# A change to a kernel

A Trainium2 kernel in raw Bass. Each change is traced through the code before it is run; then its result is given, and at the end why.

## The inputs

From the reference program:

~~~python
kernel_name = 'mk_sandwich_d2_jaxref_r8_ec12b3'
~~~

The reference program's inputs, by name, type and shape:

~~~text
L0_attn_x: float32 [4, 512, 256]
L0_attn_rms_w: float32 [256]
L0_attn_wq: float32 [256, 256]
L0_attn_bq: float32 [256]
L0_attn_wk: float32 [256, 256]
L0_attn_bk: float32 [256]
L0_attn_wv: float32 [256, 256]
L0_attn_bv: float32 [256]
L0_attn_wo: float32 [256, 256]
L0_attn_bo: float32 [256]
L0_ffn_Wg: float32 [256, 8]
L0_ffn_w1: float32 [8, 256, 1024]
L0_ffn_w2: float32 [8, 1024, 256]
L1_attn_W_qkv: float32 [768, 256]
L1_attn_W_proj: float32 [256, 256]
L1_ffn_gate_w: float32 [8, 256]
L1_ffn_w_gate: float32 [8, 128, 256]
L1_ffn_w_up: float32 [8, 128, 256]
L1_ffn_w_down: float32 [8, 256, 128]
L1_ffn_sh_gate: float32 [256, 256]
L1_ffn_sh_up: float32 [256, 256]
L1_ffn_sh_down: float32 [256, 256]
L1_ffn_se_gate_w: float32 [1, 256]
~~~

## The kernel

This version passes the check below. Parts that the changes do not touch are left out, as marked.

~~~python
from contextlib import ExitStack
import numpy as np
import concourse.bass as bass
from concourse import mybir
F32 = mybir.dt.float32
BF16 = mybir.dt.bfloat16
F32R = mybir.dt.float32r
I32 = mybir.dt.int32
U32 = mybir.dt.uint32
ALU = mybir.AluOpType
ACT = mybir.ActivationFunctionType
AX_X = mybir.AxisListType.X
P = 128
BATCH, SEQ, D = 4, 512, 256
HEADS, HD = 16, 16
KC = D // P
TPB = SEQ // P
TILES = BATCH * TPB
# ... lines 19 to 26 left out
CLEAR = TPB
E0, FF, CAP = 8, 1024, 640
FC = FF // P
CT = CAP // P
SLOTS = E0 * CAP
# ... lines 32 to 36 left out
def keep_busy(nc, ps, ident, cols, count):
    for _ in range(count):
        nc.tensor.matmul(ps[:, 0:SEQ], ident[:, :], cols, start=True, stop=True)
# ... lines 40 to 42 left out
class Joining:
    def __init__(self, nc, ctx, keep, tag, then_stats=True, shift=None):
        self.nc, self.keep, self.then_stats, self.shift = nc, keep, then_stats, shift
        sb = lambda n, shape: ctx.enter_context(nc.sbuf_tensor(f"{tag}_{n}", shape, F32))
        sem = lambda n: ctx.enter_context(nc.semaphore(f"{tag}_{n}"))
# ... lines 48 to 51 left out
        self.gate, self.minus_half = keep["gate"], keep["minus_half"]
# ... lines 53 to 73 left out
        sub = self.keep["sub"]
# ... lines 75 to 93 left out
        x, sub = self.keep["x"], self.keep["sub"]
# ... lines 95 to 128 left out
STACKS = 3
EARLY = {"qk": [P, KC, 4, P], "rms_w": [P, KC], "bias": [P, 4], "rot1": [P, SEQ], "rot2": [P, SEQ]}
SECOND = {"v": [P, KC, D], "bias_v": [P, KC], "bias_o": [P, D], "o": [P, KC, D], "g": [P, KC, E0]}
DEEP = 2 * TPB
# ... lines 133 to 177 left out
        T = (b - 1) * GROUPS
# ... lines 179 to 192 left out
        T = (b + 1) * GROUPS
# ... lines 194 to 197 left out
    last = BATCH - 1
    first = [("yt", 0, 0), ("yt", 0, 1)] + [("pr", 0, j) for j in project_order(rope)]
    values = [("v", 0, 0), ("v", 0, 1)]
    first = first + values if rope else first[:4] + values + first[4:]
# ... lines 202 to 220 left out
        T, at = start[name]
# ... lines 222 to 225 left out
def attention_phase(nc, keep, w, layer, route, w1=None, w2=None, early=None, stacks=None, wide=None, first=None):
    wide = wide or []
    rope = layer == 0
    scale = 2 * float(HD) ** -0.5 if rope else float(D) ** -0.5
    DIMS = HD // 2 if rope else HD
    PER_TILE = LEAD // (3 * DIMS)
    Q_TILES = HPG // PER_TILE
    TILE_HEADS = P // DIMS
    PT = 2 * HEADS // TILE_HEADS
    x, sub, mean, rstd, rin = keep["x"], keep["sub"], keep["mean"], keep["rstd"], keep["rin"]
    ident, identb, mask_q, minus_half = keep["ident"], keep["identb"], keep["mask_q"], keep["minus_half"]
# ... lines 237 to 240 left out
    with ExitStack() as ctx:
        def sb(name, shape, dt=F32):
            return ctx.enter_context(nc.sbuf_tensor(f"a{layer}_{name}", shape, dt))
        def psum(name, shape, dt=F32):
            return ctx.enter_context(nc.psum_tensor(f"a{layer}_{name}", shape, dt))
        def sem(name):
            held_sems.append(nc.alloc_semaphore(name=f"a{layer}_{name}"))
            return held_sems[-1]
# ... lines 249 to 292 left out
        gates, get_at = route["gates"], route["get_at"]
        if rope:
# ... lines 295 to 304 left out
            before, ones = sb("before", [P, P], BF16), sb("ones", [P, P], BF16)
            picked, rank, fits = sb("picked", [P, 2, TILES, E0]), sb("rank", [P, 2, TILES]), sb("fits", [P, 2, TILES])
            slot, far, put_at = sb("slot", [P, 2, TILES]), sb("far", [P, 2, TILES]), first["put_at"]
            slot_both, slot_e0 = sb("slot_both", [P, 2, TPB]), sb("slot_e0", [P, TPB])
            spare = [k[:, :, :].rearrange("p k n -> p (k n)") for k in k_st]
            chip_rows = [[[spare[b][:, (k * TPB + i) * D:(k * TPB + i + 1) * D] for i in range(TPB)] for k in range(2)]
                         for b in range(2)]
# ... lines 312 to 318 stand in the diff
            n_chain, n_var_ready, n_root = [[sem(f"{n}{i}") for i in range(2)] for n in ("n_chain", "n_var_ready", "n_root")]
            N_TILES = (slice(TPB, 2 * TPB), slice(2 * TPB, TILES))
# ... lines 321 to 323 left out
            slots_ready, scattered = sem("slots_ready"), first["scattered"]
        else:
            rows2 = [sb(f"rows2_{i}", [P, 2, D]) for i in range(DEEP)]
            c_stats, c_moments = sb("c_stats", [P, TPB, 6]), sb("c_moments", [P, 2, TPB, 2])
            c_var, c_inv = sb("c_var", [P, 2, TPB]), sb("c_inv", [P, TPB])
            gathered = [sem(f"gathered{i}") for i in range(DEEP)]
            scaled_done, summed, c_joined = sem("scaled_done"), sem("summed"), sem("c_joined")
            c_stats_done, c_moments_done, c_var_ready, c_root = [
                [sem(f"{n}{i}") for i in range(2)] for n in ("c_stats_done", "c_moments_done", "c_var_ready", "c_root")]
# ... lines 333 to 345 left out
        def tile(a, n):
            return a[:, n, :]
# ... lines 348 to 351 left out
        def _(sp):
# ... lines 353 to 370 left out
            def load_stacks(t):
# ... lines 372 to 376 left out
                for which in range(2):
                    if g % SHARED == 0:
                        sp.wait_ge(pieces_out[which], 16 * b * PT + 32 * (g // SHARED + 1))
                    for h in range(HPG):
                        tile_no, at = divmod(g * HPG + h, TILE_HEADS)
                        rows = slice(h % PER_TILE * 3 * DIMS, (h % PER_TILE + 1) * 3 * DIMS)
                        dst = (q_st[t % STACKS][rows, h // PER_TILE, :], k_st[t % STACKS][rows, h, :])[which]
                        src = scratch[b % 2, which * (PT // 2) + tile_no].rearrange("r (d h) s -> r d h s", h=TILE_HEADS)
                        sp.dma_start(dst.bitcast(F32), src[:, :, at, :].rearrange("r d s -> (r d) s"))\
                          .then_inc(first_keys[h] if t == 0 and which == 1 else stacked[t % STACKS], 16)
# ... lines 387 to 393 stand in the diff
            if wide:
                load_wide(0)
# ... lines 396 to 400 left out
            for t in range(1, STACKS):
                load_stacks(t)
            for T in range(STEPS):
# ... lines 404 to 411 stand in the diff
                    sp.dma_start(w2["raw"][:, :, :], w["w2"][0].rearrange("(c p) d -> p c d", p=P)).then_inc(second_in, 16)
                if g in (1, 2) and b + 1 < BATCH:
                    for at in range(PT):
                        if (at == PT - 1) == (g == 2):
                            store_pieces(b + 1, at)
# ... lines 417 to 422 stand in the diff
                  .then_inc(keep["first_rows"], 16)
        @block.gpsimd
        def _(pool):
            def normalise(b, i):
                n = b * TPB + i
                if i == 0 and rope:
                    pool.wait_ge(n_chain[min(b, 2) - 1], 3)
                    pool.wait_ge(n_root[min(b, 2) - 1], 1)
# ... lines 431 to 437 stand in the diff
                pool.wait_ge(exps, t * PROBS + (4, 8, 8, 10)[n])
                blocks = (probs[:, 0:4, 0:P], probs[:, 4:8, 0:P], probs[:, 4:8, 3 * P:SEQ],
                          probs[:, 8:10, :].rearrange("p k (h n) -> p (k h) n", h=2)[:, :, 0:P])[n]
                nc.gpsimd.affine_select(out=blocks, in_=blocks, compare_op=ALU.is_ge, fill=0.0, base=0,
                                        pattern=[[0, HPG], [1, P]], channel_multiplier=-1).then_inc(masked, 1)
# ... lines 443 to 488 left out
            def scatter(n, choices=(0, 1)):
# ... lines 490 to 492 left out
                for k in choices:
                    nc.gpsimd.indirect_dma_start(
                        out=w["dispatched"][:, :], out_offset=bass.IndirectOffsetOnAxis(ap=put_at[:, k, n:n + 1], axis=0),
                        in_=sub[:, n, :], in_offset=None, bounds_check=SLOTS - 1, oob_is_err=False).then_inc(scattered, 16)
            def slot_columns():
                emptied(pool, ("out", 2, 1))
                nc.gpsimd.iota(columns.rearrange("p (t n) -> p t n", t=CT), [[1, CT], [CT, P]], base=0, channel_multiplier=0,
                               allow_small_or_imprecise_dtypes=True).then_inc(columns_ready, 1)
            def rows_lower(b, i):
                pool.wait_ge(rows_hi, (b - 2) * TPB + i + 1)
# ... lines 503 to 512 stand in the diff
                        bounds_check=SLOTS - 1, oob_is_err=False).then_inc(gathered[n % DEEP], 16)
# ... lines 514 to 518 left out
            if rope:
# ... lines 520 to 527 left out
                first_root(0, 1)
                first_root(1, 1)
# ... lines 530 to 538 stand in the diff
                    gather(n)
                combine_root(0, 1)
# ... lines 541 to 604 left out
        def _(act):
# ... lines 606 to 671 left out
            def rows_upper(i):
                act.wait_ge(ry_ready, 2 * TPB + i + 1)
                nc.scalar.copy(chip_rows[0][0][i], tile(sub, 2 * TPB + i)).then_inc(rows_hi, 1)
            def rows_of_last(i):
                n = (BATCH - 1) * TPB + i
                act.wait_ge(bias_ready, 1)
                nc.scalar.activation(chip_rows[1][0][i], tile(x, n), ACT.Identity, bias=row_bias[:, i:i + 1],
                                     scale=rstd[:, n:n + 1]).then_inc(rows_hi, 1)
# ... lines 680 to 686 stand in the diff
                kind, b, n = name
                if kind == "yt":
                    y_evac(b, n)
                elif kind == "rt":
# ... lines 691 to 705 left out
            def clear_stack(i):
                nc.scalar.copy(k_st[i][0:LEAD, :, :],
                               keep["level"][0:LEAD, 0:1].unsqueeze(1).to_broadcast([LEAD, HPG, SEQ])).then_inc(cleared_rows, 1)
                put_ones(i)
# ... lines 710 to 712 left out
            def clear_values(count):
# ... lines 714 to 717 left out
                for b in range(2):
                    last = nc.scalar.copy(v[:, b, :, :, HD:HD + 1].rearrange("p i h c -> p i (h c)"),
                                          level(1, v[:, b, :, :, HD:HD + 1].rearrange("p i h c -> p i (h c)")))
                last.then_inc(v_ready, 1)
            if not rope:
# ... lines 723 to 730 stand in the diff
                y_evac(0, c)
            if rope:
                put_ones(1)
                clear_stack(2)
# ... lines 735 to 740 left out
            for i in range(2):
                v_evac(0, i)
# ... lines 743 to 748 stand in the diff
                b, g = divmod(T, GROUPS)
                for s in range(MAXES):
# ... lines 751 to 755 left out
                    if prob_at(T, s):
# ... lines 757 to 760 left out
                        nc.scalar.activation(probs[:, k, :], ps_b[k % B_BANKS][:, :], ACT.Exp,
                                             scale=scale).then_inc(exps, 1)
# ... lines 763 to 806 left out
        def _(pe):
# ... lines 808 to 944 left out
            def first_of_memory():
                pe.wait_ge(keep["first_rows"], 16)
                for c in range(KC):
                    for t in range(CT):
                        for a, z in ((t * P, min(t * P + P, HALF)), (max(t * P, HALF), t * P + P)):
                            if a < z:
# ... lines 951 to 957 stand in the diff
                    pe.wait_ge(hot_e0, 2 * n + half + 1)
                    for c in range(KC):
                        for k, ready in ((0, rows_hi), (1, rows_lo)):
# ... lines 961 to 967 stand in the diff
                pe.wait_ge(weights_in, 16 * 3)
# ... lines 969 to 993 left out
            turn_identity(nc, ps_b[1], ident, 30 if rope else 14)
            def late_turns(T, s):
# ... lines 996 to 1002 stand in the diff
                    if T < STEPS:
                        if s == 0:
                            if not rope and T < STACKS:
# ... lines 1006 to 1032 left out
            for name in FINAL:
                if rope and name in FINAL_TURNS:
                    if name == ("ot", BATCH - 1, 0):
                        pe.wait_ge(exps, STEPS * PROBS)
# ... lines 1037 to 1047 stand in the diff
        def _(dve):
            def first_rows():
                for i in range(TPB):
                    nc.vector.tensor_scalar(tile(sub, i), tile(x, i), mean[:, i:i + 1], (rin if rope else rstd)[:, i:i + 1],
                                            ALU.subtract, ALU.mult).then_inc(y_first, 1)
# ... lines 1053 to 1169 left out
            def after(ins):
                links[0] += 1
                ins.then_inc(chain, 1)
                dve.wait_ge(chain, links[0])
# ... lines 1174 to 1246 left out
            def weigh(b):
                at = slice(b * TPB, (b + 1) * TPB)
                dve.wait_ge(exp_done, (b + 1) * TPB)
                after(nc.vector.tensor_reduce(total[:, at], expd[:, at, 0:E0], AX_X, ALU.add))
                after(nc.vector.reciprocal(inv_total[:, at], total[:, at]))
                nc.vector.tensor_tensor(gates[:, 0, at], expd[:, at, E0], inv_total[:, at], ALU.mult)
                after(nc.vector.tensor_tensor(gates[:, 1, at], expd[:, at, E0 + 1], inv_total[:, at], ALU.mult))
# ... lines 1254 to 1259 stand in the diff
                        dve.wait_ge(keep["x_loaded"][n // TPB], 16)
                    last = nc.vector.bn_stats(n_stats[:, n, :], tile(x, n))
                return last
            def first_variance(r):
# ... lines 1264 to 1269 left out
                nc.vector.tensor_scalar(n_rms[:, at], n_moments[:, at, 1], 1.0 + EPS, EPS * EPS, ALU.mult,
                                        ALU.add).then_inc(n_var_ready[r], 1)
                nc.vector.tensor_scalar(n_var[:, at], n_moments[:, at, 1], EPS, None, ALU.add).then_inc(n_var_ready[r], 1)
                nc.vector.tensor_copy(mean[:, at], n_moments[:, at, 0]).then_inc(n_chain[r], 1)
# ... lines 1274 to 1280 stand in the diff
                nc.vector.scalar_tensor_tensor(tile(sub, n), rows2[n % DEEP][:, 1, :], gates[:, 1, n:n + 1],
                                               rows2[n % DEEP][:, 0, :], ALU.mult, ALU.add).then_inc(summed, 1)
                dve.wait_ge(summed, n + 1)
                nc.vector.bn_stats(c_stats[:, i, :], tile(sub, n)).then_inc(c_stats_done[0], 1)
            def combine_variance(which, b):
                dve.wait_ge(c_stats_done[which], (b + 1) * TPB)
                for i in range(TPB):
                    last = nc.vector.bn_aggr(c_moments[:, which, i, :], c_stats[:, i, :])
                last.then_inc(c_moments_done[which], 1)
                dve.wait_ge(c_moments_done[which], b + 1)
                if which == 1:
                    nc.vector.tensor_copy(mean[:, b * TPB:(b + 1) * TPB], c_moments[:, 1, :, 0])
                nc.vector.tensor_scalar(c_var[:, which, :], c_moments[:, which, :, 1], EPS, None,
                                        ALU.add).then_inc(c_var_ready[which], 1)
# ... lines 1295 to 1323 left out
            if rope:
# ... lines 1325 to 1335 left out
                turn_first()
                lower_first()
# ... lines 1338 to 1347 stand in the diff
                    combine_stats(0, i)
                combine_variance(1, 0)
# ... lines 1350 to 1366 left out
            for T in range(STEPS + 2):
                b, g = divmod(T, GROUPS)
                for s in range(MAXES):
# ... lines 1370 to 1404 left out
                        choose_at((T - 13) // 2 + (T == 14))
                    if rope and (T, s) in ((13, 8), (16, 2), (17, 10)):
# ... lines 1407 to 1412 stand in the diff
                        if (T, s) == (2, 0):
                            combine_sum(2, 3)
# ... lines 1415 to 1463 left out
def setup_phase(nc, keep, x_in, early, stacks, w):
    x, ident, identb = keep["x"], keep["ident"], keep["identb"]
    with ExitStack() as ctx:
        filled, built = ctx.enter_context(nc.semaphore("filled")), ctx.enter_context(nc.semaphore("built"))
# ... lines 1468 to 1509 left out
def norm_phase(nc, keep, stacks, x_in, early, w):
    x, mean, rstd, rin = keep["x"], keep["mean"], keep["rstd"], keep["rin"]
    lo, hi = 0, TPB
    with ExitStack() as ctx:
        def sb(n, shape, dt=F32):
            return ctx.enter_context(nc.sbuf_tensor(f"norm_{n}", shape, dt))
        def sem(n):
            return ctx.enter_context(nc.semaphore(f"norm_{n}"))
# ... lines 1518 to 1555 left out
            def after(ins):
                done[0] += 1
                ins.then_inc(chain, 1)
                dve.wait_ge(chain, done[0])
# ... lines 1560 to 1572 left out
def keep_all(nc, ctx):
    def sb(name, shape, dt=F32):
        return ctx.enter_context(nc.sbuf_tensor(f"kept_{name}", shape, dt))
    return {"x": sb("x", [P, XT, D]), "sub": sb("sub", [P, XT, D]), "mean": sb("mean", [P, XT]),
# ... lines 1577 to 1579 left out
            "gate": ctx.enter_context(nc.semaphore("gate"))}
# ... lines 1581 to 1586 left out
    return (np.where(even, cos, sin).astype(np.float32), np.where(even, -sin, cos).astype(np.float32))
def head_columns(a, dims, heads):
# ... lines 1589 to 1595 stand in the diff
    U_FILLS, T_FILLS, O_FILLS = 2 * FC, -(-KC * CT // 4), CT
    U_BANKS, T_BANKS, O_BANKS = 4, 2, 2
    W2_AT = 5
    with ExitStack() as ctx:
        def sb(n, shape, dt=F32):
            return ctx.enter_context(nc.sbuf_tensor(f"exp_{n}", shape, dt))
        def sem(n):
            return ctx.enter_context(nc.semaphore(f"exp_{n}"))
        def banks(n, count):
            return [ctx.enter_context(nc.psum_tensor(f"exp_ps_{n}{i}", [P, SEQ], F32)) for i in range(count)]
        rows = [w1["rows"], sb("rows1", [P, CT, D])]
        x_t = [sb(f"x_t_{n}", [P, KC * CAP], F32R) for n in ("hi", "lo")]
        h = [sb(f"h_{n}", [P, FC, CAP], F32R) for n in ("hi", "lo")]
# ... lines 1609 to 1614 stand in the diff
        u_full, u_hi, u_free = sem("u_full"), sem("u_hi"), sem("u_free")
        t_full, t_hi, t_free = sem("t_full"), sem("t_hi"), sem("t_free")
        o_full, o_free = sem("o_full"), sem("o_free")
        w1_hi_ready, w2_hi_ready = sem("w1_hi_ready"), sem("w2_hi_ready")
        w1_ready, w2_ready = sem("w1_ready"), sem("w2_ready")
        gate = keep["gate"]
        dispatched, results = w["dispatched"], w["results"]
# ... lines 1622 to 1638 left out
        def _(sp):
            for p in range(PAIR):
                sp.sem_inc(stored[p], 16)
            sp.sem_inc(w2_in, 16)
# ... lines 1643 to 1648 stand in the diff
            with sp.Fori(0, E0 // PAIR - 1) as it:
                for p in range(PAIR):
                    e = it * PAIR + p
# ... lines 1652 to 1658 left out
            sp.wait_ge(w2_ready, E0 - 1)
            load_weights(sp, "w2", w2, w2_in, E0 - 1)
# ... lines 1661 to 1666 stand in the diff
                sp.dma_start(results[(E0 - 1) * CAP:E0 * CAP, :].rearrange("(p t) d -> p (t d)", t=CT)[:, cols],
                             out[PAIR - 1][:, cols]).then_inc(stored[PAIR - 1], 16)
            sp.wait_ge(stored[0], 16 * (E0 // PAIR + 1))
            sp.wait_ge(stored[PAIR - 1], 16 * (E0 // PAIR + O_FILLS))
# ... lines 1671 to 1676 stand in the diff
                    nc.gpsimd.indirect_dma_start(
                        out=dispatched[:, :], out_offset=bass.IndirectOffsetOnAxis(ap=first["put_at"][:, k, n:n + 1], axis=0),
                        in_=keep["sub"][:, n, :], in_offset=None, bounds_check=SLOTS - 1,
                        oob_is_err=False).then_inc(first["scattered"], 16)
            def lower(of, hi_ready, count, ready):
                held(pool, gate, hi_ready, count)
                nc.gpsimd.tensor_tensor(of["lo"][:, :, :], of["raw"][:, :, :], of["hi"][:, :, :].bitcast(F32),
                                        ALU.subtract).then_inc(ready, 1)
            with pool.Fori(0, E0 // PAIR) as it:
# ... lines 1686 to 1691 stand in the diff
                src, dst = t_block(n)
                act.wait_ge(t_full, fills(it, p, T_FILLS, n + 1))
                nc.scalar.copy(x_t[0][:, dst], ps_t[(p * T_FILLS + n) % T_BANKS][:, src]).then_inc(t_hi, 1)
            def upper(of, loaded, count, ready):
                act.wait_ge(loaded, count)
                nc.scalar.copy(of["hi"][:, :, :], of["raw"][:, :, :]).then_inc(ready, 1)
# ... lines 1698 to 1700 left out
            with act.Fori(0, E0 // PAIR) as it:
                for p in range(PAIR):
                    for n in range(U_FILLS):
                        f, half = divmod(n, 2)
                        act.wait_ge(u_full, fills(it, p, U_FILLS, n + 1))
                        nc.scalar.activation(h[0][:, f, half * HALF:(half + 1) * HALF],
                                             ps_u[n % U_BANKS][:, 0:HALF], ACT.Relu).then_inc(u_hi, 1)
                        if n == W2_AT:
                            upper(w2, w2_in, it * 32 + 16 * (p + 1), w2_hi_ready)
                    t_upper(it, p + 1, 0)
# ... lines 1711 to 1716 stand in the diff
            dve.sem_inc(t_free, T_BANKS)
            dve.sem_inc(o_free, O_BANKS)
            def t_lower(it, p, n):
                src, dst = t_block(n)
                dve.wait_ge(t_hi, fills(it, p, T_FILLS, n + 1))
# ... lines 1722 to 1737 left out
            with dve.Fori(0, E0 // PAIR) as it:
                for p in range(PAIR):
                    for n in range(U_FILLS):
                        f, half = divmod(n, 2)
                        cols = slice(half * HALF, (half + 1) * HALF)
                        dve.wait_ge(u_hi, fills(it, p, U_FILLS, n + 1))
# ... lines 1744 to 1753 stand in the diff
                pe.wait_ge(t_free, fills(it, p, T_FILLS, fill + 1))
                bank = ps_t[(p * T_FILLS + fill) % T_BANKS]
                for n in range(4 * fill, min(4 * fill + 4, KC * CT)):
# ... lines 1757 to 1772 left out
            def outputs(it, p, t):
# ... lines 1774 to 1778 left out
                for f in range(FC):
                    if t == 0:
                        pe.wait_ge(u_free, fills(it, p, U_FILLS, U_BANKS + 2 * f + 1))
                    nc.tensor.matmul(bank[:, :], h[0][:, f, rows_at], w2["both"][:, f, :, :].rearrange("p k d -> p (k d)"),
                                     start=(f == 0), stop=False, skip_group_check=True)
                    last = nc.tensor.matmul(bank[:, 0:D], h[1][:, f, rows_at], w2["hi"][:, f, :], start=False,
# ... lines 1785 to 1791 stand in the diff
                    pe.wait_ge(w1_ready, it * PAIR + (p + 1))
                    hidden(it, p)
                    pe.wait_ge(w2_ready, it * PAIR + (p + 1))
                    for t in range(CT):
                        outputs(it, p, t)
                        if t == 0:
# ... lines 1798 to 1803 stand in the diff
    NR = NE + NE % 2
    LO_AT = 16
# ... lines 1806 to 1808 left out
    with ExitStack() as ctx:
        def sb(n, shape, dt=F32):
            return ctx.enter_context(nc.sbuf_tensor(f"dense_{n}", shape, dt))
        def psum(n, shape, dt=F32):
            return ctx.enter_context(nc.psum_tensor(f"dense_{n}", shape, dt))
        def sem(n):
            return ctx.enter_context(nc.semaphore(f"dense_{n}"))
# ... lines 1816 to 1832 left out
        ps_g, ps_u, ps_x, ps_t = [psum(f"ps_{n}", [P, SEQ]) for n in "guxt"]
# ... lines 1834 to 1837 left out
        y_ready, y_hi, t_full, t_free = sem("y_ready"), sem("y_hi"), sem("t_full"), sem("t_free")
# ... lines 1839 to 1841 left out
        down_done, out_done, stored, gate = sem("down_done"), sem("out_done"), sem("stored"), keep["gate"]
# ... lines 1843 to 2093 left out
            def after(ins, b, c):
                ins.then_inc(chain, 1)
                dve.wait_ge(chain, c if b == 0 else CHAIN_0 + (b - 1) * CHAIN_N + c)
# ... lines 2097 to 2226 left out
def program(nc, io, out):
    with ExitStack() as ctx:
        keep = keep_all(nc, ctx)
        scratch = [nc.dram_tensor(f"scratch{i}", (2, n, 3, P, SEQ), F32, kind="Internal").ap() for i, n in enumerate((2, 4))]
        dispatched = nc.dram_tensor("dispatched", ((E0 + 1) * CAP, D), F32, kind="Internal").ap()
        results = nc.dram_tensor("results", (SLOTS, D), F32, kind="Internal").ap()
        mix_rows = nc.dram_tensor("mix_rows", (BATCH, E1 + 1, SEQ), F32, kind="Internal").ap()
        keep["cleared"] = ctx.enter_context(nc.semaphore("cleared"))
        keep["x_loaded"] = [ctx.enter_context(nc.semaphore(f"x_loaded{b}")) for b in range(BATCH)]
        keep["early_in"] = {n: ctx.enter_context(nc.semaphore(f"early_{n}")) for n in EARLY | SECOND}
        keep["first_rows"] = ctx.enter_context(nc.semaphore("first_rows"))
        keep["table_in"] = ctx.enter_context(nc.semaphore("table_in"))
        route = {"gates": ctx.enter_context(nc.sbuf_tensor("gates", [P, 2, TILES], F32)),
                 "get_at": ctx.enter_context(nc.sbuf_tensor("get_at", [P, 2, TILES], U32))}
# ... lines 2241 to 2247 stand in the diff
            w2 = {"raw": moe.enter_context(nc.sbuf_tensor("w2_raw", [P, FC, D], F32))}
            experts = {n[3:]: a for n, a in io.items() if n.startswith("m0_")} | {"dispatched": dispatched,
                                                                                 "results": results}
            first = {n[3:]: a for n, a in io.items() if n.startswith("a0_")} | experts | {"scratch": scratch[0]}
            with ExitStack() as soon:
                early = {n: soon.enter_context(nc.sbuf_tensor(f"early_{n}", shape, F32))
                         for n, shape in (EARLY | SECOND).items()}
                stacks = stack_buffers(lambda n, shape, dt=F32: soon.enter_context(nc.sbuf_tensor(f"a0_{n}", shape, dt)), True)
                setup_phase(nc, keep, io["x"], early, stacks, first)
                norm_phase(nc, keep, stacks, io["x"], early, first)
# ... lines 2258 to 2264 stand in the diff
                        | {"scratch": scratch[1], "results": results}, 1, route, wide=wide)
        dense_phase(nc, keep, {n[3:]: a for n, a in io.items() if n.startswith("m1_")} | {"mix_rows": mix_rows}, wide, out)
# ... lines 2267 to 2290 left out
def kernel(**inputs):
# ... lines 2292 to 2295 left out
    io = {n[3:]: nc.dram_tensor(n, v.shape, mybir.dt.from_np(v.dtype), kind="ExternalInput").ap()
# ... lines 2297 to 2300 left out
~~~

## The check

Each version is built for the chip and then run in the instruction-level simulator with its race detector on. The run must end, and the outputs must be finite and agree with the reference within bounds. A version can fail by a data race, a semaphore race, a deadlock, NaN or inf, wrong values, a read of memory that it has not written, or a refusal by the build. The simulator fills memory that was never written with NaN and refuses most reads of bytes that still belong to an earlier tile. The race detector takes semaphore waits and drains, with what follows from them, as order. Queue order serves between TensorE's matmuls and transposes, except in the row-tile case below; on another engine it does not order a compute instruction's write after an earlier compute instruction's read, whatever the distance. It also counts as data races, when nothing orders them, two engines on one PSUM bank and 32-partition quadrant, reads included; two matmuls from different row tiles of one tiling mode into one bank and quadrant; and two Pool instructions in which different Q7 cores both read or both write the same 16 partitions, the cores being counted from each operand's start partition. A wait on an engine's compute instruction covers its earlier compute instructions. Most reads of SBUF or PSUM bytes last written under another tensor's name are refused, padding included.

## Change 1, to the kernel above

~~~diff
--- before.py
+++ after.py
@@ -312,7 +312,7 @@
             HALF = CAP // 2
             halves = [spare[2][:, m * HALF:(m + 1) * HALF] for m in range(6)]
             halves += [a[:, 0:HALF] for a in hi + lo] + [a[:, 0, 0:HALF] for a in q_st[0:2]]
-            row_bias = sb("row_bias", [P, TPB])
+            row_bias, last_gate = sb("row_bias", [P, TPB]), sb("last_gate", [P, 2, TPB])
             columns = resid[0][:, :, :].rearrange("p i d -> p (i d)")[:, 0:CAP]
             columns_ready, hot_e0, rows_hi, rows_lo = sem("columns_ready"), sem("hot_e0"), sem("rows_hi"), sem("rows_lo")
             bias_ready, tile_added = sem("bias_ready"), sem("tile_added")
@@ -387,7 +387,8 @@
             def clear_slots(first, last):
                 for m in range(first, last):
                     e, at = divmod(m, 2)
-                    slots = w["dispatched"][e * CAP:(e + 1) * CAP, :].rearrange("(p t) d -> p t d", t=CT)
+                    rows = w["dispatched"][e * CAP:(e + 1) * CAP, :] if e <= E0 else w["results"][(E0 - 1) * CAP:E0 * CAP, :]
+                    slots = rows.rearrange("(p t) d -> p t d", t=CT)
                     a, n = at * CLEAR, min(CLEAR, CT - at * CLEAR)
                     sp.dma_start(slots[:, a:a + n, :], sub[:, TILES - CLEAR:TILES - CLEAR + n, :])\
                       .then_inc(keep["cleared"], 16)
@@ -404,8 +405,8 @@
                 b, g = divmod(T, GROUPS)
                 if STACKS <= T + 1 < STEPS:
                     load_stacks(T + 1)
-                if rope and T < 6:
-                    clear_slots(3 * T, 3 * T + 3)
+                if rope and T < 7:
+                    clear_slots(3 * T, min(3 * T + 3, 2 * (E0 + 2)))
                 if rope and T == 9:
                     sp.dma_start(w1["raw"][:, :, :], w["w1"][0].rearrange("(c p) f -> p c f", p=P)).then_inc(first_in, 16)
                 if rope and T == 12:
@@ -417,6 +418,8 @@
                 if wide and g == 3 and b + 1 < BATCH:
                     load_wide(b + 1)
             if rope:
+                sp.wait_ge(first["slots_in"], 1)
+                sp.dma_start(first["list"], first["slots"][:, :]).then_inc(first["slots_out"], 16)
                 sp.wait_ge(second_in, 16)
                 sp.wait_ge(scattered, 16 * 2 * 2 * TPB)
                 sp.dma_start(w1["rows"][:, :, :], w["dispatched"][0:CAP, :].rearrange("(p t) d -> p t d", t=CT))\
@@ -431,7 +434,7 @@
                 elif i == 0:
                     pool.wait_ge(c_root[1], b + 1)
                 if b == BATCH - 1 and i == 0 and rope:
-                    pool.wait_ge(keep["cleared"], 16 * (E0 + 1) * -(-CT // CLEAR))
+                    pool.wait_ge(keep["cleared"], 16 * (E0 + 2) * -(-CT // CLEAR))
                 nc.gpsimd.tensor_scalar(tile(sub, n), tile(x, n), mean[:, n:n + 1],
                                         (rin if rope else rstd)[:, n:n + 1], ALU.subtract, ALU.mult).then_inc(y_ready, 1)
             def causal(t, n):
@@ -503,10 +506,10 @@
                 pool.wait_ge(ry_ready, b * TPB + i + 1)
                 nc.gpsimd.tensor_tensor(chip_rows[b - 2][1][i], tile(sub, b * TPB + i), chip_rows[b - 2][0][i].bitcast(F32),
                                         ALU.subtract).then_inc(rows_lo, 1)
-            def gather(n):
+            def gather(n, choices=(0, 1)):
                 if n >= DEEP:
                     pool.wait_ge(summed, n - DEEP + 1)
-                for k in range(2):
+                for k in choices:
                     nc.gpsimd.indirect_dma_start(
                         out=rows2[n % DEEP][:, k, :], out_offset=None, in_=w["results"][:, :],
                         in_offset=bass.IndirectOffsetOnAxis(ap=get_at[:, k, n:n + 1], axis=0),
@@ -530,9 +533,9 @@
                 route_tables()
                 pool.wait_ge(keep["early_in"]["bias_o"], 16)
             else:
-                for n in range(TPB + 1):
-                    gather(n)
+                gather(TPB, (0,))
                 combine_root(0, 0)
+                gather(TPB, (1,))
                 gather(TPB + 1)
                 combine_root(1, 0)
                 for n in range(TPB + 2, 2 * TPB):
@@ -680,7 +683,7 @@
                 nc.scalar.activation(tile(sub, n), tile(x, n), ACT.Identity, bias=row_bias[:, i:i + 1],
                                      scale=rstd[:, n:n + 1]).then_inc(ry_ready, 1)
             def combine_scale(n):
-                act.wait_ge(gathered[n % DEEP], 32 * (n // DEEP + 1))
+                act.wait_ge(gathered[n % DEEP], 32 * ((n - TPB) // DEEP + 1))
                 nc.scalar.activation(rows2[n % DEEP][:, 0, :], rows2[n % DEEP][:, 0, :], ACT.Identity,
                                      scale=gates[:, 0, n:n + 1]).then_inc(scaled_done, 1)
             def evac(name):
@@ -723,8 +726,6 @@
                 clear_stack(0)
                 nc.scalar.copy(nm[:, :, 0:LEAD], level(0, nm[:, :, 0:LEAD])).then_inc(v_zeroed, 1)
                 clear_values(2 * TPB + 1)
-                for i in range(1, STACKS):
-                    clear_stack(i)
             if rope:
                 act.wait_ge(keep["early_in"]["rms_w"], 16)
             for c in range(KC):
@@ -743,6 +744,8 @@
             if not rope:
                 for j in ORDER[2:4]:
                     upper_evac(0, j)
+                for i in range(1, STACKS):
+                    clear_stack(i)
             else:
                 act.wait_ge(keep["early_in"]["bias_v"], 16)
             for T in range(STEPS + 2):
@@ -951,7 +954,7 @@
                                 half = a // HALF
                                 nc.tensor.matmul(first["banks"][2 * c + half][:, a - half * HALF:z - half * HALF],
                                                  w1["rows"][:, t, c * P:(c + 1) * P], ident[:, a - t * P:z - t * P],
-                                                 start=(a == half * HALF), stop=False, skip_group_check=True)
+                                                 start=False, stop=False, skip_group_check=True)
             def first_of_chip(b, i):
                 for half in range(2):
                     n = (b - 2) * TPB + i
@@ -961,7 +964,7 @@
                             pe.wait_ge(ready, n + 1)
                             last = nc.tensor.matmul(first["banks"][2 * c + half][:, 0:HALF],
                                                     chip_rows[b - 2][k][i][:, c * P:(c + 1) * P],
-                                                    halves[(2 * n + half) % len(halves)], start=False,
+                                                    halves[(2 * n + half) % len(halves)], start=(n == 0 and k == 0),
                                                     stop=(n == 2 * TPB - 1 and k == 1), skip_group_check=True)
                 last.then_inc(tile_added, 1)
             if not rope:
@@ -996,7 +999,7 @@
                 if rope and T == STEPS and LAG <= s:
                     pe.wait_ge(a_free, STEPS * MAXES)
                     turn_identity(nc, ps_a[0], ident, 2)
-            FINAL_TURNS = {("ot", BATCH - 1, 0): 1, ("rk", 2, 0): 1, ("rt", BATCH - 1, 0): 3, ("lg", BATCH - 1, 0): 1}
+            FINAL_TURNS = {("ot", BATCH - 1, 0): 1, ("rk", 2, 0): 1, ("rt", BATCH - 1, 0): 1}
             TURNS = {(12, 9): 2, (12, 10): 2, (13, 0): 2, (13, 8): 2, (13, 9): 2, (15, 9): 3, (15, 10): 3}
             for T in range(STEPS + 2):
                 for s in range(MAXES):
@@ -1037,11 +1040,14 @@
                     keep_busy(nc, ps_b[1], ident, mask_f[:, :], FINAL_TURNS[name])
                 if rope and name == ("rk", BATCH - 1, 0):
                     first_of_memory()
-                    first_of_chip(2, 0)
                 fill_whole(name)
+                if rope and name == ("out", BATCH - 1, 1):
+                    for i in range(2):
+                        first_of_chip(2, i)
+                if rope and name == ("rt", BATCH - 1, 1):
+                    first_of_chip(2, 2)
             if rope:
-                for i in range(1, TPB):
-                    first_of_chip(2, i)
+                first_of_chip(2, TPB - 1)
                 for i in range(TPB):
                     first_of_chip(3, i)
         @block.vector
@@ -1254,6 +1260,14 @@
                 after(nc.vector.tensor_tensor(gates[:, :, at], gates[:, :, at], fits[:, :, at], ALU.mult))
                 after(nc.vector.tensor_tensor(slot[:, :, at], slot[:, :, at], fits[:, :, at], ALU.mult))
                 after(nc.vector.tensor_copy(get_at[:, :, at], slot[:, :, at]))
+            def last_expert_of_first():
+                at = slice(0, TPB)
+                nc.vector.tensor_tensor(first["slots"][:, :], slot[:, 0, at], slot[:, 1, at], ALU.max).then_inc(first["slots_in"], 1)
+                for k in range(2):
+                    last = nc.vector.scalar_tensor_tensor(last_gate[:, k, :], slot[:, k, at], float((E0 - 1) * CAP),
+                                                          gates[:, k, at], ALU.is_ge, ALU.mult)
+                after(last)
+                after(nc.vector.tensor_tensor(first["gate"][:, :], last_gate[:, 0, :], last_gate[:, 1, :], ALU.add))
             def first_stats(n0, n1):
                 for n in range(n0, n1):
                     if n % TPB == 0:
@@ -1274,7 +1288,7 @@
             def combine_sum(b, i):
                 n = b * TPB + i
                 if b < 2:
-                    dve.wait_ge(gathered[n % DEEP], 32 * (n // DEEP + 1))
+                    dve.wait_ge(gathered[n % DEEP], 32 * ((n - TPB) // DEEP + 1))
                     nc.vector.tensor_scalar(rows2[n % DEEP][:, 0, :], rows2[n % DEEP][:, 0, :], gates[:, 0, n:n + 1], None,
                                             ALU.mult).then_inc(scaled_done, 1)
                 dve.wait_ge(scaled_done, n + 1)
@@ -1338,10 +1352,12 @@
                 first_stats(3 * TPB, TILES).then_inc(n_chain[1], 1)
                 first_variance(1)
             else:
+                for i in range(TPB):
+                    nc.vector.bn_stats(c_stats[:, i, :], tile(sub, i)).then_inc(c_stats_done[0], 1)
+                combine_variance(0, 0)
+                dve.sem_inc(scaled_done, TPB)
+                dve.sem_inc(summed, TPB)
                 small_constants()
-                for i in range(TPB):
-                    combine_sum(0, i)
-                combine_variance(0, 0)
                 for i in range(TPB):
                     combine_join(0, i)
                 for i in range(TPB):
@@ -1407,6 +1423,8 @@
                         count((T - 13) // 2)
                     if rope and (T, s) in ((16, 3), (17, 5)):
                         weigh(T - 16)
+                    if rope and (T, s) == (16, 3):
+                        last_expert_of_first()
                     if not rope and T < 8:
                         if T == 1 and s in (5, 7, 9):
                             combine_sum(2, (s - 5) // 2)
@@ -1589,7 +1607,7 @@
     return a.reshape(a.shape[0], HEADS, HD)[:, heads][:, :, dims].transpose(0, 2, 1).reshape(a.shape[0], P)
 def chunked(a):
     return np.ascontiguousarray(np.moveaxis(a.reshape(a.shape[0] // P, P, *a.shape[1:]), 0, 1))
-def expert_phase(nc, keep, w, w1, w2, first):
+def expert_phase(nc, keep, w, w1, w2, first, route):
     ident = keep["ident"]
     PAIR = 2
     HALF = CAP // 2
@@ -1609,6 +1627,15 @@
         out = [sb(f"out{i}", [P, CT * D]) for i in range(PAIR)]
         ps_u, ps_t, ps_o = first["banks"], banks("t", T_BANKS), banks("o", O_BANKS)
         first_hi, first_lo = sem("first_hi"), sem("first_lo")
+        sub, gates, get_at = keep["sub"], route["gates"], route["get_at"]
+        slot_rows, slot_ids, slot_hot = sb("slot_rows", [P, SEQ]), sb("slot_ids", [P, CT]), sb("slot_hot", [P, CT, SEQ], F32R)
+        slot_rows_in, ids_ready, hots_done = sem("slot_rows_in"), sem("ids_ready"), sem("hots_done")
+        near_rows, near_scaled, near_sums, near_done = sem("near_rows"), sem("near_scaled"), sem("near_sums"), sem("near_done")
+        last_hi, last_lo, end_lo, picked_full = sem("last_hi"), sem("last_lo"), sem("end_lo"), sem("picked_full")
+        def last_part(k, t):
+            return x_t[k][:, t * D:(t + 1) * D]
+        def picked(i):
+            return ps_u[i][:, 0:D]
         FIRST = (0, 2, 1, 3)
         rows_in, stored = [[sem(f"{n}{i}") for i in range(PAIR)] for n in ("rows_in", "stored")]
         w1_in, w2_in = sem("w1_in"), sem("w2_in")
@@ -1643,6 +1670,9 @@
             sp.wait_ge(keep["first_rows"], 16)
             sp.sem_inc(rows_in[0], 16)
             load_weights(sp, "w1", w1, w1_in, 1)
+            sp.wait_ge(first["slots_out"], 16)
+            sp.dma_start(slot_rows[:, :], first["list"].rearrange("p n -> (p n)").unsqueeze(0).to_broadcast([P, SEQ]))\
+              .then_inc(slot_rows_in, 16)
             sp.wait_ge(first["scattered"], 16 * 2 * TILES)
             load_rows(sp, 1, 1)
             load_rows(sp, 2, 0)
@@ -1661,6 +1691,7 @@
             sp.wait_ge(w1_ready, E0)
             sp.sem_inc(w1_in, 16)
             store(sp, E0 // PAIR - 1, 0)
+            sp.wait_ge(near_rows, 16 * 2 * TPB)
             for n in range(O_FILLS):
                 cols = slice(n * D, (n + 1) * D)
                 sp.wait_ge(o_free, E0 * O_FILLS - O_FILLS + n + 1 + O_BANKS)
@@ -1671,6 +1702,8 @@
         @block.gpsimd
         def _(pool):
             pool.sem_inc(w1_ready, 1)
+            nc.gpsimd.iota(slot_ids[:, :], [[1, CT]], base=(E0 - 1) * CAP, channel_multiplier=CT,
+                           allow_small_or_imprecise_dtypes=True).then_inc(ids_ready, 1)
             pool.wait_ge(u_full, 2)
             for n in range(LATE, TILES):
                 for k in range(2):
@@ -1686,6 +1719,19 @@
                 for p in range(PAIR):
                     lower(w2, w2_hi_ready, it * PAIR + (p + 1), w2_ready)
                     lower(w1, w1_hi_ready, it * PAIR + (p + 1), w1_ready)
+            pool.wait_ge(stored[0], 16 * (E0 // PAIR + 1))
+            pool.wait_ge(stored[1], 16 * (E0 // PAIR))
+            pool.wait_ge(first["scattered"], 16 * 2 * TILES)
+            for n in range(TPB):
+                for k in range(2):
+                    nc.gpsimd.indirect_dma_start(
+                        out=sub[:, k * TPB + n, :], out_offset=None, in_=results[:, :],
+                        in_offset=bass.IndirectOffsetOnAxis(ap=get_at[:, k, n:n + 1], axis=0),
+                        bounds_check=SLOTS - 1, oob_is_err=False).then_inc(near_rows, 16)
+            for t in range(CT - 1):
+                pool.wait_ge(last_hi, t + 1)
+                nc.gpsimd.tensor_tensor(last_part(1, t), out[PAIR - 1][:, t * D:(t + 1) * D], last_part(0, t).bitcast(F32),
+                                        ALU.subtract).then_inc(last_lo, 1)
         @block.scalar
         def _(act):
             def t_upper(it, p, n):
@@ -1711,6 +1757,15 @@
                     upper(w1, w1_in, it * 32 + 16 * (p + 1), w1_hi_ready)
                     for n in range(1, T_FILLS):
                         t_upper(it, p + 1, n)
+            act.wait_ge(t_free, E0 * T_FILLS + T_FILLS + T_BANKS)
+            for t in range(CT):
+                act.wait_ge(o_free, (E0 - 1) * O_FILLS + t + 1 + O_BANKS)
+                nc.scalar.copy(last_part(0, t), out[PAIR - 1][:, t * D:(t + 1) * D]).then_inc(last_hi, 1)
+                if t == CT - 2:
+                    act.wait_ge(near_rows, 16 * 2 * TPB)
+                    for n in range(TPB):
+                        nc.scalar.activation(sub[:, n, :], sub[:, n, :], ACT.Identity, scale=gates[:, 0, n:n + 1])\
+                            .then_inc(near_scaled, 1)
         @block.vector
         def _(dve):
             dve.sem_inc(u_free, U_BANKS)
@@ -1744,10 +1799,29 @@
                         nc.vector.scalar_tensor_tensor(h[1][:, f, cols], ps_u[n % U_BANKS][:, 0:HALF], 0.0,
                                                        h[0][:, f, cols].bitcast(F32), ALU.max,
                                                        ALU.subtract).then_inc(u_free, 1)
+                        if p == 1 and n % 3 == 0 and n // 3 < CT:
+                            if n == 0:
+                                dve.wait_ge(slot_rows_in, 16)
+                                dve.wait_ge(ids_ready, 1)
+                            nc.vector.tensor_scalar(slot_hot[:, n // 3, :].rearrange("q (i p) -> q i p", i=TPB),
+                                                    slot_rows[:, :].rearrange("q (p i) -> q i p", i=TPB), slot_ids[:, n // 3:n // 3 + 1], None,
+                                                    ALU.is_equal).then_inc(hots_done, 1)
                     for n in range(O_FILLS):
                         if n < T_FILLS:
                             t_lower(it, p + 1, n)
                         out_copy(it, p, n)
+            dve.wait_ge(last_hi, CT)
+            nc.vector.tensor_tensor(last_part(1, CT - 1), out[PAIR - 1][:, (CT - 1) * D:CT * D],
+                                    last_part(0, CT - 1).bitcast(F32), ALU.subtract).then_inc(end_lo, 1)
+            for n in range(TPB):
+                dve.wait_ge(near_scaled, n + 1)
+                nc.vector.scalar_tensor_tensor(sub[:, n, :], sub[:, TPB + n, :], gates[:, 1, n:n + 1], sub[:, n, :], ALU.mult,
+                                               ALU.add).then_inc(near_sums, 1)
+            dve.wait_ge(near_sums, TPB)
+            for n in range(TPB):
+                dve.wait_ge(picked_full, n + 1)
+                nc.vector.scalar_tensor_tensor(sub[:, n, :], picked(n), first["gate"][:, n:n + 1], sub[:, n, :], ALU.mult,
+                                               ALU.add).then_inc(near_done, 1)
         @block.tensor
         def _(pe):
             def transposes(it, p, fill):
@@ -1785,7 +1859,7 @@
                                             stop=(f == FC - 1), skip_group_check=True)
                 last.then_inc(o_full, 1)
             pe.sem_inc(t_full, T_FILLS)
-            keep_busy(nc, ps_o[0], ident, keep["x"][:, 0:2, :].rearrange("p a d -> p (a d)"), 2)
+            keep_busy(nc, ps_o[0], ident, keep["x"][:, 0:2, :].rearrange("p a d -> p (a d)"), 1)
             with pe.Fori(0, E0 // PAIR) as it:
                 for p in range(PAIR):
                     pe.wait_ge(t_free, fills(it, p, T_FILLS, T_FILLS + T_BANKS))
@@ -1798,6 +1872,21 @@
                             pe.wait_ge(rows_in[1 - p], it * 16 + 16 * (1 + p))
                         if t < T_FILLS:
                             transposes(it, p + 1, t)
+            pe.wait_ge(u_free, E0 * U_FILLS + U_BANKS)
+            pe.wait_ge(hots_done, CT * (E0 // PAIR))
+            for t in range(CT):
+                pe.wait_ge(last_hi, t + 1)
+                if t < CT - 1:
+                    pe.wait_ge(last_lo, t + 1)
+                else:
+                    pe.wait_ge(end_lo, 1)
+                for i in range(TPB):
+                    for k in range(2):
+                        last = nc.tensor.matmul(picked(i), slot_hot[:, t, i * P:(i + 1) * P], last_part(k, t),
+                                                start=(t == 0 and k == 0), stop=(t == CT - 1 and k == 1),
+                                                skip_group_check=True)
+                    if t == CT - 1:
+                        last.then_inc(picked_full, 1)
 def dense_phase(nc, keep, w, wide, out):
     x, sub, mean, rstd, ident = keep["x"], keep["sub"], keep["mean"], keep["rstd"], keep["ident"]
     NE = E1 + 1
@@ -2241,7 +2330,12 @@
         with ExitStack() as moe:
             first_expert = {"banks": [moe.enter_context(nc.psum_tensor(f"shared{i}", [P, SEQ], F32)) for i in range(4)],
                             "put_at": moe.enter_context(nc.sbuf_tensor("put_at", [P, 2, TILES], U32)),
-                            "scattered": moe.enter_context(nc.semaphore("scattered"))}
+                            "scattered": moe.enter_context(nc.semaphore("scattered")),
+                            "slots": moe.enter_context(nc.sbuf_tensor("last_slots", [P, TPB], F32)),
+                            "gate": moe.enter_context(nc.sbuf_tensor("last_gate", [P, TPB], F32)),
+                            "slots_in": moe.enter_context(nc.semaphore("last_slots_in")),
+                            "slots_out": moe.enter_context(nc.semaphore("last_slots_out")),
+                            "list": nc.dram_tensor("last_list", (P, TPB), F32, kind="Internal").ap()}
             w1 = {part: moe.enter_context(nc.sbuf_tensor(f"w1_{part}", [P, KC, FF], F32 if part == "raw" else F32R))
                   for part in ("raw", "hi", "lo")}
             w1["rows"] = moe.enter_context(nc.sbuf_tensor("exp_rows0", [P, CT, D], F32))
@@ -2258,7 +2352,7 @@
                 attention_phase(nc, keep, first, 0, route, w1, w2, early, stacks, first=first_expert)
             w2["both"] = moe.enter_context(nc.sbuf_tensor("w2_both", [P, FC, 2, D], F32R))
             w2 |= {"hi": w2["both"][:, :, 0, :], "lo": w2["both"][:, :, 1, :]}
-            expert_phase(nc, keep, experts, w1, w2, first_expert)
+            expert_phase(nc, keep, experts, w1, w2, first_expert, route)
         wide = [(io[f"m1_{n}"], *(ctx.enter_context(nc.sbuf_tensor(f"w_{n}_{part}", [P, KC, HB * H1], F32R))
                                   for part in ("hi", "lo"))) for n in ("gate", "up")]
         attention_phase(nc, keep, {n[3:]: a for n, a in io.items() if n.startswith("a1_")}
~~~

### Trace

1. Hunks in order.
- Attention, layer 0: new `last_gate`.
- `clear_slots` also covers the `results` rows of expert 7 and runs for `T < 7`. The `cleared` target becomes 16*10*2.
- SP writes `first["list"]` after `slots_in`.
- `gather` takes `choices`, and layer 1 gathers only from tile 4. The `gathered` targets use `n - TPB`.
- ACT stack clears move later.
- PE: `start` moves from `first_of_memory` to `first_of_chip` (n=0, k=0). The chip calls move earlier in FINAL, and fewer `keep_busy` fillers remain.
- DVE: `last_expert_of_first`. Layer 1 takes its stats straight from `sub` and adds 4 to `scaled_done` and `summed`.
- Expert phase: slot ids, one-hots, gathers into `sub` 0..7, and a selection matmul in `ps_u`. `program` allocates the new names.

2. Clears. CT=5 and CLEAR=4 give two DMAs per region. T=0..5 does m=0..17, and T=6 does `18..min(21, 20)`, so 20 DMAs give 320. The target is 16*10*2=320. For m=18,19, e=9 > 8 selects `results[(E0-1)*CAP:E0*CAP]`, with `t` 0..3 then 4, so every row is covered. Is the zero source overwritten first? Pool waits on `cleared` before normalising batch 3, which starts with tile 12, the first tile of the source. At T=6 the clear is issued before the piece stores of that step. The exact pool step of batch 3 is left out, but its pieces are for steps 12 on. Closed as far as printed.

3. Slots and gate. `weigh(0)` ends with `after(...)` on gates, slot and get_at, so the reads in `last_expert_of_first` are ordered. Overflowed choices hold slot 0 and gate 0. If one choice is expert 7, its slot is >= 4480 and exceeds that of any other expert, so `max` picks it. `after(last)` covers both k writes before the add. SP waits `slots_in` >= 1, writes the list, and increments `slots_out` by 16. DVE reaches (16,3) inside its step loop. The PE wait on `first_rows` is in FINAL, after its loop, so the added SP wait forms no printed cycle.

4. Indices of the selection. The list is flat p*4+i, broadcast to every partition and viewed "q (p i) -> q i p". `slot_ids[q,t]` = 4480 + 5q + t. `out[1]` is stored as "(p t) d", so partition q, block t is slot 4480+5q+t. With lhsT `slot_hot[:, t, i*P:(i+1)*P]`, the output partition is the token and the contraction is q. This matches. The hot writes happen at n=0,3,6,9,12 with p=1 over 4 trips, 20 increments. PE waits CT*4=20. Rewrites in later trips are separated by the `u_free`/`u_full`/`u_hi` circuit through PE and ACT.

5. Near gathers. `stored[0]`: 16 initial plus experts 0,2,4,6 = 80, target 16*5=80. `stored[1]`: 16 plus experts 1,3,5 = 64, target 64. Expert 7 stores only after `near_rows` >= 128, and 8 gathers give 128. Could SP, pool and ACT block each other? SP issues the expert 6 store before waiting, pool gathers before its `last_hi` waits, and ACT copies blocks 0..3 before waiting `near_rows`. No cycle. Final `stored[1]`: 16+48+80=144, target 16*9=144. Expert 7 rows read as zeros, thanks to step 2, so no NaN enters. The overwritten `sub` tiles 0..7 were scatter sources, and pool waits `scattered` >= 512 for all 32 DMAs.

6. Reuse of `x_t`. T_FILLS=3. PE already requires `t_free` >= 5 before expert 0, so 5 exist at the start. 8*3 further lowers give 29, and ACT waits 24+3+2=29. Every `t_lower` is then finished. Hidden products of expert 7 come before its outputs, and `o_free` >= 35+t+1+2 means output t of that expert is copied. The PE transposes read rows, not `x_t`. Pool writes lo 0..3 after `last_hi`, and DVE writes lo 4 after `last_hi` 5. PE waits `last_lo` or `end_lo` accordingly. Widths: 5*256=1280=KC*CAP.

7. PSUM of the selection. `u_free`: 4 + 8*16 = 132, target 8*16+4. Bank i takes group i, `start` only at t=0,k=0. On the last t, bank 0 is signalled and read by DVE while PE writes bank 1, which are separate banks. The DVE op has one PSUM input. `near_sums` >= 4 orders the in-place `sub` updates, and `near_scaled` orders ACT before DVE.

8. Layer 1. `combine_variance(0, 0)` waits 4 and four `bn_stats` increment. `sub` 0..3 was last written by DVE in the expert block under the same tensor. Reading it relies on the join between blocks, whose lines are not printed. Gather slots: n=4..7 use 4..7 and n=8..11 use 0..3, both with target 32; n=12..15 use 4..7, (12-4)//8+1=2, target 64. n=12 waits `summed` >= 5, which is the seed 4 plus tile 4. n=8..11 are released by the seed, and buffers 0..3 have no earlier user. `scaled_done` for n=4 is 4+1=5. Tile 4 is split as k=0 then k=1, still 32. The later ACT clears follow evacuations that need PE projections. The printed lines show no dependence of these on stacks 1 or 2, though PE's waits there are left out.

9. Accumulation start. The Trainium skill's PSUM page says a first-flag matmul clears the whole bank on the written quadrants. Chip tile 0, k=0 writes 0:HALF on 128 partitions of each of four banks with start, and all later writes add on those columns. This needs chip tile (2,0) before `first_of_memory`. The former follows `("out", 3, 1)`, the latter precedes `("rk", 3, 0)`. Ranks need logits, which need router transposes of the outputs, so the order holds by data flow.

10. Could PE block at the earlier chip calls? It waits `hot_e0`, `rows_hi` and `rows_lo` for tiles 8, 9 and 10. These depend on `("rk", 2, 0)` and on ACT, pool and DVE positions, all left out, as is FINAL. Could `keep_busy` on `ps_b[1]` before `("rt", 3, 0)` overwrite a begun shared bank? The alias of `ps_b` is left out, as is whether that name follows the chip calls. Nothing printed shows a fault; both remain open.

11. Space. Expert additions are 2048+20+10240 bytes. Main terms: x and sub about 32 KiB, w1 24, w2 24, rows 10, x_t 10, h 40, out 10, sum 150, plus 12 new and small constants, under about 208. Attention grows by under 100 bytes. The selection matmul's pair is F32R on both sides.

12. All printed counts and indices agree. The riskiest new access is the gather of `results` for expert 7 rows before their store. It is closed by the clears behind `cleared` and by `sp.wait_ge(near_rows, 16 * 2 * TPB)`. The remaining risk is the earlier chip calls of step 10, as a hang or an overwritten sum. The forecast is a pass.

Verdict before the run: it passes the check (chance of passing: 72 in 100).

### Result

The version passed the check.

## Why change 1 passed

A near version failed with a data race:

~~~text
PsumBankConflict: PSUM bank conflict (core 0): DVE READ(shared0) and the earlier PE WRITE(shared0) both use PSUM bank 0, partitions 0-31, and nothing orders them: the earlier instruction is PE instruction #2756 and engine DVE is only synchronized with PE instructions through #2754.
Prior Instruction I-6015 :  PE Matmult out=[dt.float32@shared0_set+256:[[512, 128], [1, 256]]] in=[dt.float32r@exp_x_t_lo_set+1024:[[1280, 128], [1, 256]], dt.float32r@exp_slot_hot_set+2176:[[2560, 128], [1, 128]]] start_tensor_calc=False stop_tensor_calc=True tile_size=(128, 128) tile_position=(0, 0)  update:S[exp_picked_full]++1
[cut]
~~~

From that version to this one:

~~~diff
--- before.py
+++ after.py
@@ -1636,5 +1636,5 @@
             return x_t[k][:, t * D:(t + 1) * D]
         def picked(i):
-            return ps_u[i // 2][:, i % 2 * D:(i % 2 + 1) * D]
+            return ps_u[i][:, 0:D]
         FIRST = (0, 2, 1, 3)
         rows_in, stored = [[sem(f"{n}{i}") for i in range(PAIR)] for n in ("rows_in", "stored")]
@@ -1884,5 +1884,5 @@
                     for k in range(2):
                         last = nc.tensor.matmul(picked(i), slot_hot[:, t, i * P:(i + 1) * P], last_part(k, t),
-                                                start=(t == 0 and k == 0 and i % 2 == 0), stop=(t == CT - 1 and k == 1),
+                                                start=(t == 0 and k == 0), stop=(t == CT - 1 and k == 1),
                                                 skip_group_check=True)
                     if t == CT - 1:
~~~

The easiest place to break is the handover of the selection sums from PE to DVE. At t = 4, PE finishes tile i and increments `picked_full`. DVE then waits only `picked_full` >= n + 1 and reads `picked(n)`, while PE is still issuing the matmuls of the next tile.

`return ps_u[i][:, 0:D]` gives each of the four tiles its own bank, so DVE's read and PE's writes meet in no bank. With four separate banks, each tile also needs its own `start=(t == 0 and k == 0)`.

The near version put two tiles in one bank: `ps_u[i // 2][:, i % 2 * D:(i % 2 + 1) * D]`. Its message names the PE write `shared0_set+256`. The operand offsets 1024 = 4*256 and 2176 = 4*512 + 128 identify t = 4, i = 1, in the lo part (k = 1). DVE was ordered only through #2754 and read shared0, likely tile 0, while #2756 was unordered.

The deciding rule is in the PSUM page and the message: two engines conflict on one bank and 32-partition quadrant even at disjoint columns, so waits must guard by bank.

The trace in hindsight. The forecast was right. Step 7 decided it: it names "separate banks" for tiles 0 and 1 under `picked_full`, the exact point where the near version failed. Step 12 ranked the expert 7 gather as riskier, and that access is also closed. The recount agrees: `cleared` 320, `stored[0]` 80, `stored[1]` 64 and then 144, `t_free` 29, `u_free` 132, `hots_done` 20. The pass settles, for the simulator, the doubts of step 10 on the earlier chip calls and `keep_busy`, and the block join and stack clears of step 8. Steps 2, 8, 9 and 10 rested partly on left-out lines.

To carry over. When several PSUM results are handed to another engine one at a time while TensorE still writes the rest, check that each result released by its own semaphore count has a bank of its own, or at least 32-partition quadrants of it that the rest do not use, and, where the sums begin with `start`, that each such result gets its own `start`.
